# A change to a kernel

A Trainium2 kernel in Tile. Each change is traced through the code before it is run; then its result is given, and at the end why.

## The inputs

From the reference program:

~~~python
kernel_name = 'mk_seq_preln_d1_jaxref_r4_1d669d'
~~~

The reference program's inputs, by name, type and shape:

~~~text
L0_attn_x: float32 [8, 1024, 256]
L0_attn_ln_g: float32 [256]
L0_attn_ln_b: float32 [256]
L0_attn_W_in: float32 [256, 1024]
L0_attn_conv_w: float32 [512, 1, 4]
L0_attn_conv_b: float32 [512]
L0_attn_W_xproj: float32 [512, 96]
L0_attn_W_dt: float32 [64, 512]
L0_attn_b_dt: float32 [512]
L0_attn_A_log: float32 [512, 16]
L0_attn_D_param: float32 [512]
L0_attn_W_out: float32 [512, 256]
L0_ffn_Wg: float32 [256, 8]
L0_ffn_bg: float32 [8]
L0_ffn_W1: float32 [8, 256, 512]
L0_ffn_b1: float32 [8, 512]
L0_ffn_W2: float32 [8, 512, 256]
L0_ffn_b2: float32 [8, 256]
L0_ffn_gamma: float32 [256]
L0_ffn_beta: float32 [256]
~~~

## The kernel

This version passes the check below.

~~~python
from contextlib import ExitStack
import concourse.bass as bass
import concourse.tile as tile
from concourse import mybir
from concourse._compat import with_exitstack
F32 = mybir.dt.float32
F32R = mybir.dt.float32r
BF16 = mybir.dt.bfloat16
I32 = mybir.dt.int32
U32 = mybir.dt.uint32
AF = mybir.ActivationFunctionType
ALU = mybir.AluOpType
AX = mybir.AxisListType
PSUM = bass.MemoryType.PSUM
DRAM = bass.MemoryType.DRAM
B, L, DM = 8, 1024, 256
NTOK = B * L
DI = 512
NS = 16
DTR = 64
NE = 8
FF = 512
TC = 256
NCH = L // TC
NTT = NTOK // 128
EPS = 1e-5
MT = 256
NMT = (2 * NTOK + NE * (MT - 1)) // MT
RW = 260
WROW = 2308
NROW = NMT * MT
@with_exitstack
def tile_mamba_moe(
    ctx: ExitStack,
    tc: tile.TileContext,
    x, ln_g, ln_b, W_in, conv_w, conv_b, W_xproj, W_dt, b_dt, A_log, D_param, W_out,
    Wg, bg, b2, gamma, beta, wpack,
    c_ident, c_mask, c_su, c_dest, c_k33, c_desc, c_pcol, c_eidx,
    out,
):
    nc = tc.nc
    ve, se, ge, pe = nc.vector, nc.scalar, nc.gpsimd, nc.tensor
    dram = ctx.enter_context(tc.tile_pool(name="dram", bufs=1, space=DRAM))
    x1_d = dram.tile([NTOK, DM], F32, name="x1_d")
    xb_d = dram.tile([NTOK, DM], F32, name="xb_d")
    c_d = dram.tile([NS, NTOK], F32, name="c_d")
    xs_d = dram.tile([NROW, RW], F32, name="xs_d")
    o_d = dram.tile([2 * NTOK, DM], F32, name="o_d")
    keep = ctx.enter_context(tc.tile_pool(name="keep", bufs=1))
    ident = keep.tile([128, 128], F32, name="ident")
    nc.sync.dma_start(ident, c_ident)
    su = keep.tile([128, 128], F32, name="su")
    nc.sync.dma_start(su, c_su)
    ones = keep.tile([128, 128], F32, name="ones")
    ge.memset(ones, 1.0)
    mhalf = keep.tile([128, 16], F32, name="mhalf")
    ge.memset(mhalf, -0.5)
    rc = keep.tile([128, NE], F32, name="rc")
    ve.memset(rc, 0.0)
    desc = keep.tile([128, NE], F32, name="desc")
    nc.sync.dma_start(desc, c_desc)
    dest = keep.tile([128, 2, NTT], I32, name="dest")
    nc.sync.dma_start(dest, c_dest)
    eidx = keep.tile([128, NE], F32, name="eidx")
    nc.sync.dma_start(eidx, c_eidx)
    pcol = keep.tile([128, 1], F32, name="pcol")
    nc.sync.dma_start(pcol, c_pcol)
    k33 = keep.tile([128, 33], F32, name="k33")
    nc.sync.dma_start(k33, c_k33)
    alloc = keep.tile([128, NE], F32, name="alloc")
    ve.memset(alloc, 0.0)
    p0 = keep.tile([128, NE], F32, name="p0")
    ve.memset(p0, 0.0)
    tot = keep.tile([128, 1], F32, name="tot")
    ve.memset(tot, 0.0)
    pex = keep.tile([128, 1], F32, name="pex")
    ve.memset(pex, 0.0)
    def rstd(dst, var, tmp, n):
        ve.tensor_scalar(tmp, var, EPS, None, ALU.add)
        ge.tensor_tensor(dst, tmp, mhalf[:, :n], ALU.pow)
    with ExitStack() as p1:
        cst = p1.enter_context(tc.tile_pool(name="cst", bufs=1))
        wdp = p1.enter_context(tc.tile_pool(name="wdp", bufs=3, space=DRAM))
        psb = p1.enter_context(tc.tile_pool(name="psb", bufs=2, space=PSUM))
        psy = p1.enter_context(tc.tile_pool(name="psy", bufs=1, space=PSUM))
        psm = p1.enter_context(tc.tile_pool(name="psm", bufs=2, space=PSUM))
        identb = cst.tile([128, 128], BF16, name="identb")
        ve.tensor_copy(identb, ident)
        mask = cst.tile([128, 16, 4], BF16, name="mask")
        wih = cst.tile([128, 2, 2 * DI], F32R, name="wih")
        wil = cst.tile([128, 2, 2 * DI], F32R, name="wil")
        wdh = cst.tile([128, DI], F32R, name="wdh")
        wdl = cst.tile([128, DI], F32R, name="wdl")
        with tc.tile_pool(name="ld", bufs=1) as ld:
            mf = ld.tile([128, 16], F32, name="mf")
            nc.sync.dma_start(mf, c_mask)
            ve.tensor_copy(mask, mf.unsqueeze(2).broadcast_to([128, 16, 4]))
            wi = ld.tile([128, 2, 2 * DI], F32, name="wi")
            nc.sync.dma_start(wi, W_in.rearrange("(k p) f -> p k f", p=128))
            ve.tensor_copy(wih, wi)
            ve.tensor_tensor(wil, wi, wih.bitcast(F32), ALU.subtract)
            wd = ld.tile([128, DI], F32, name="wd")
            nc.sync.dma_start(wd[0:64], W_dt)
            nc.sync.dma_start(wd[64:128], W_dt)
            ve.tensor_copy(wdh, wd)
            ve.tensor_tensor(wdl, wd, wdh.bitcast(F32), ALU.subtract)
        sb1 = p1.enter_context(tc.tile_pool(name="sb1", bufs=1))
        sb2 = p1.enter_context(tc.tile_pool(name="sb2", bufs=2))
        sb3 = p1.enter_context(tc.tile_pool(name="sb3", bufs=3))
        wx = cst.tile([128, 4, 96], F32, name="wx")
        nc.sync.dma_start(wx, W_xproj.rearrange("(k p) f -> p k f", p=128))
        wo = cst.tile([128, 4, DM], F32, name="wo")
        nc.sync.dma_start(wo, W_out.rearrange("(k p) f -> p k f", p=128))
        wg = cst.tile([128, 2, NE], F32, name="wg")
        nc.sync.dma_start(wg, Wg.rearrange("(k p) f -> p k f", p=128))
        bgs = cst.tile([128, NE], F32, name="bgs")
        nc.sync.dma_start(bgs, bg.partition_broadcast(128))
        cw = cst.tile([128, 4, 4], F32, name="cw")
        nc.sync.dma_start(cw, conv_w.rearrange("(k p) o f -> p k (o f)", p=128))
        cb = cst.tile([128, 4], F32, name="cb")
        nc.sync.dma_start(cb, conv_b.rearrange("(k p) -> p k", p=128))
        bdt = cst.tile([128, 4], F32, name="bdt")
        nc.sync.dma_start(bdt, b_dt.rearrange("(k p) -> p k", p=128))
        dp = cst.tile([128, 4], F32, name="dp")
        nc.sync.dma_start(dp, D_param.rearrange("(k p) -> p k", p=128))
        lg = cst.tile([128, 2], F32, name="lg")
        nc.sync.dma_start(lg, ln_g.rearrange("(k p) -> p k", p=128))
        lb = cst.tile([128, 2], F32, name="lb")
        nc.sync.dma_start(lb, ln_b.rearrange("(k p) -> p k", p=128))
        Aneg = cst.tile([128, 4, NS], F32, name="Aneg")
        nc.sync.dma_start(Aneg, A_log.rearrange("(k p) f -> p k f", p=128))
        se.activation(Aneg, Aneg, AF.Exp)
        ve.tensor_scalar(Aneg, Aneg, -1.0, None, ALU.mult)
        st = cst.tile([128, 4, NS], F32, name="st")
        xin = cst.tile([128, 4, TC + 3], F32, name="xin")
        patt = cst.tile([128, RW], F32, name="patt")
        ve.memset(patt, 0.0)
        ve.memset(patt[:, 256:257].bitcast(I32), 2 * NTOK)
        nc.sync.dma_start(
            xs_d.rearrange("(r p) c -> p r c", p=128),
            patt.unsqueeze(1).broadcast_to([128, NROW // 128, RW]),
        )
        F = {}
        LG = {}
        def front(c):
            b, q = divmod(c, NCH)
            T0 = c * TC
            xt = sb2.tile([128, 2, DM], F32, name="xt")
            nc.sync.dma_start(xt, x[b, q * TC : (q + 1) * TC, :].rearrange("(i p) d -> p i d", p=128))
            yield
            bn = sb2.tile([128, 2, 6], F32, name="bn")
            mv = sb2.tile([128, 2, 2], F32, name="mv")
            for i in range(2):
                ve.bn_stats(bn[:, i, :], xt[:, i, :])
            for i in range(2):
                ve.bn_aggr(mv[:, i, :], bn[:, i, :])
            sc = sb2.tile([128, 6, 2], F32, name="sc")
            rstd(sc[:, 0, :], mv[:, :, 1], sc[:, 1, :], 2)
            yield
            ve.tensor_tensor(sc[:, 1, :], sc[:, 0, :], sc[:, 0, :], ALU.mult)
            ve.tensor_tensor(sc[:, 1, :], sc[:, 1, :], mv[:, :, 1], ALU.mult)
            ve.tensor_scalar(sc[:, 4, :], sc[:, 0, :], 1.0, None, ALU.add)
            ve.tensor_tensor(sc[:, 5, :], sc[:, 0, :], mv[:, :, 0], ALU.mult)
            rstd(sc[:, 2, :], sc[:, 1, :], sc[:, 3, :], 2)
            xs = sb3.tile([128, 2, DM], F32, name="xs")
            for i in range(2):
                ve.tensor_scalar(xs[:, i, :], xt[:, i, :], sc[:, 4, i : i + 1], sc[:, 5, i : i + 1], ALU.mult, ALU.subtract)
            yield
            ve.tensor_tensor(sc[:, 2, :], sc[:, 2, :], sc[:, 0, :], ALU.mult)
            for i in range(2):
                ve.tensor_scalar(xt[:, i, :], xt[:, i, :], mv[:, i, 0:1], sc[:, 2, i : i + 1], ALU.subtract, ALU.mult)
            yield
            tp = psm.tile([128, 2, TC], F32, name="pm")
            for i in range(2):
                for k in range(2):
                    pe.transpose(tp[:, k, i * 128 : (i + 1) * 128], xt[:, i, k * 128 : (k + 1) * 128], ident)
            yield
            hT = sb1.tile([128, 2, TC], F32, name="hT")
            for k in range(2):
                se.activation(hT[:, k, :], tp[:, k, :], AF.Identity, scale=lg[:, k : k + 1], bias=lb[:, k : k + 1])
            hh = sb1.tile([128, 2, TC], F32R, name="hh")
            hl = sb1.tile([128, 2, TC], F32R, name="hl")
            yield
            ve.tensor_copy(hh, hT)
            ve.tensor_tensor(hl, hT, hh.bitcast(F32), ALU.subtract)
            if q == 0:
                ve.memset(xin[:, :, 0:3], 0.0)
            else:
                ve.tensor_copy(xin[:, :, 0:3], xin[:, :, TC : TC + 3])
            yield
            usz = sb3.tile([128, 8, TC], F32, name="usz")
            u = usz[:, 0:4, :]
            pend = []
            for pr in range(4):
                pm = psm.tile([128, 2, TC], F32, name="pm")
                for j in range(2):
                    ch = (pr * 2 + j) * 128
                    n = 0
                    for k in range(2):
                        for w_, h_ in ((wil, hh), (wih, hl), (wih, hh)):
                            pe.matmul(pm[:, j, :], w_[:, k, ch : ch + 128], h_[:, k, :], start=(n == 0), stop=(n == 5))
                            n += 1
                yield
                if pr < 2:
                    se.copy(xin[:, 2 * pr : 2 * pr + 2, 3:], pm)
                else:
                    se.copy(usz[:, 2 * pr : 2 * pr + 2, :], pm)
                if pr >= 1:
                    for d in (2 * pr - 2, 2 * pr - 1) if pr < 3 else ():
                        ve.tensor_scalar(u[:, d, :], xin[:, d, 0:TC], cw[:, d, 0:1], cb[:, d : d + 1], ALU.mult, ALU.add)
                        for t in range(1, 4):
                            ve.scalar_tensor_tensor(u[:, d, :], xin[:, d, t : t + TC], cw[:, d, t : t + 1], u[:, d, :], ALU.mult, ALU.add)
            yield
            se.activation(usz, usz, AF.Silu)
            se.preload_act_table_set("natural_log_exp_and_others")
            yield
            px = psm.tile([128, 2 * TC], F32, name="pm")
            for k in range(4):
                pe.matmul(px[0:96, 0:TC], wx[:, k, :], u[:, k, :], start=(k == 0), stop=(k == 3))
            yield
            dts = sb1.tile([128, TC], F32R, name="dts")
            se.copy(dts[0:64], px[0:64, 0:TC])
            bc = sb1.tile([128, TC], F32, name="bc")
            se.copy(bc[64:96], px[64:96, 0:TC])
            nc.sync.dma_start(c_d[:, T0 : T0 + TC], bc[80:96])
            ve.tensor_tensor(dts[64:128], px[0:64, 0:TC], dts[0:64].bitcast(F32), ALU.subtract)
            yield
            delta = sb2.tile([128, 4, TC], F32, name="delta")
            w = sb1.tile([128, 4, TC], F32, name="w")
            for pr in range(2):
                pm = psm.tile([128, 2, TC], F32, name="pm")
                for j in range(2):
                    d = pr * 2 + j
                    pe.matmul(pm[:, j, :], wdl[:, d * 128 : (d + 1) * 128], dts, start=True, stop=False)
                    pe.matmul(pm[:, j, :], wdh[:, d * 128 : (d + 1) * 128], dts, start=False, stop=True)
                yield
                for j in range(2):
                    d = pr * 2 + j
                    se.activation(delta[:, d, :], pm[:, j, :], AF.Identity, bias=bdt[:, d : d + 1])
            yield
            ve.tensor_scalar(w, delta, 40.0, None, ALU.min)
            bhl = sb1.tile([128, 16, 8, 16], BF16, name="bhl")
            bq = bc[64:80].rearrange("p (k t) -> p k t", t=16)
            br = sb1.tile([128, 16, 16], F32, name="br")
            b3 = [16, 16, 3, 16]
            ve.tensor_copy(bhl[64:80, :, 0:7:3, :], bq.unsqueeze(2).broadcast_to(b3))
            ve.tensor_tensor(br[64:80], bq, bhl[64:80, :, 0, :], ALU.subtract)
            ve.tensor_copy(bhl[64:80, :, 1:8:3, :], br[64:80].unsqueeze(2).broadcast_to(b3))
            b2_ = [16, 16, 2, 16]
            ve.tensor_tensor(
                bhl[64:80, :, 2:6:3, :], br[64:80].unsqueeze(2).broadcast_to(b2_), bhl[64:80, :, 1:2, :].broadcast_to(b2_), ALU.subtract
            )
            yield
            se.activation(w, w, AF.Exp)
            se.activation(w, w, AF.Ln, bias=1.0)
            pb = psm.tile([128, 16, NS], F32, name="pm")
            for tb in range(16):
                pe.matmul(pb[:, tb, :], bhl[64:80, tb].rearrange("p c t -> p (c t)"), identb[64:80, 64:80], start=True, stop=True)
            b4 = sb2.tile([128, 16, NS], BF16, name="b4")
            yield
            ve.tensor_tensor(delta, delta, w, ALU.max)
            ge.tensor_tensor(w, delta, u, ALU.mult)
            se.copy(b4, pb)
            yield
            wt = sb1.tile([128, 3, 2, DI], BF16, name="wt")
            wr = sb1.tile([128, DI], F32, name="wr")
            w_d = wdp.tile([3, TC, DI], BF16, name="w_d")
            for i in range(2):
                pm = psm.tile([128, DI], F32, name="pm")
                for d in range(4):
                    pe.transpose(pm[:, d * 128 : (d + 1) * 128], w[:, d, i * 128 : (i + 1) * 128], ident)
                yield
                se.copy(wt[:, 0, i, :], pm)
                ve.tensor_tensor(wr, pm, wt[:, 0, i, :], ALU.subtract)
                yield
                se.copy(wt[:, 1, i, :], wr)
                ve.tensor_tensor(wt[:, 2, i, :], wr, wt[:, 1, i, :], ALU.subtract)
                for p in range(3):
                    nc.sync.dma_start(w_d[p, i * 128 : (i + 1) * 128, :], wt[:, p, i, :])
            yield
            w4 = sb2.tile([128, 16, DI], BF16, name="w4")
            for cc in range(8):
                nc.sync.dma_start(w4[16 * cc : 16 * cc + 16], w_d[cc // 3].rearrange("(k t) d -> t k d", t=16))
            F[c] = dict(u=u, sz=usz[:, 4:8, :], delta=delta, w4=w4, b4=b4, xs=xs)
            yield
        P = {}
        def pc(i):
            c, r = divmod(i, 16)
            return c, r // 4, r % 4
        def stA(i):
            c, nq, d = pc(i)
            a = sb3.tile([128, 4, TC], F32, name="a")
            for k in range(4):
                n = nq * 4 + k
                se.activation(a[:, k, :], F[c]["delta"][:, d, :], AF.Exp, scale=Aneg[:, d, n : n + 1])
            P[i] = dict(a=a)
        def stR(i):
            c, nq, d = pc(i)
            T0 = c * TC
            n0 = nq * 4
            cbc = sb2.tile([128, 4, TC], F32, name="cbc")
            nc.sync.dma_start(cbc, c_d[n0 : n0 + 4, T0 : T0 + TC].partition_broadcast(128))
            R = sb2.tile([128, 16, 16, 4], BF16, name="R")
            RS = [128, 16, 16, 4]
            ve.tensor_tensor(
                R, F[c]["b4"][:, :, n0 : n0 + 4].unsqueeze(2).broadcast_to(RS), mask.unsqueeze(1).broadcast_to(RS), ALU.mult
            )
            F[c]["R", nq] = R
            F[c]["C", nq] = cbc
        def stB(i):
            c, nq, d = pc(i)
            R = F[c]["R", nq]
            w4 = F[c]["w4"]
            pb = psb.tile([128, TC * 4], F32, name="pb")
            for tb in range(16):
                pe.matmul(
                    pb[:, tb * 64 : (tb + 1) * 64],
                    w4[:, tb, d * 128 : (d + 1) * 128],
                    R[:, tb].rearrange("p t n -> p (t n)"),
                    start=True, stop=True,
                )
            P[i]["pb"] = pb
        def stS(i):
            c, nq, d = pc(i)
            q = c % NCH
            n0 = nq * 4
            f = P[i]
            s = sb3.tile([128, 4, TC], F32, name="s")
            for k in range(4):
                init = 0.0 if q == 0 else st[:, d, n0 + k : n0 + k + 1]
                ve.tensor_tensor_scan(s[:, k, :], f["a"][:, k, :], f["pb"][:, k : TC * 4 : 4], init, ALU.mult, ALU.add)
            if q < NCH - 1:
                ve.tensor_copy(st[:, d, n0 : n0 + 4], s[:, :, TC - 1])
            p = sb3.tile([128, 4, TC], F32, name="p")
            ge.tensor_tensor(p, s, F[c]["C", nq], ALU.mult)
            f["p"] = p
        def stY(i):
            c, nq, d = pc(i)
            f = F[c]
            if nq == 0 and d == 0:
                f["ys"] = [psy.tile([128, 2, TC], F32, name=f"py{h}") for h in range(2)]
            p = P.pop(i)["p"]
            for k in range(4):
                pe.matmul(
                    f["ys"][d // 2][:, d % 2, :], ident, p[:, k, :],
                    start=(nq == 0 and k == 0 and d % 2 == 0), stop=(nq == 3 and k == 3 and d % 2 == 1),
                )
        def post(c):
            b, q = divmod(c, NCH)
            T0 = c * TC
            f = F.pop(c)
            g = sb1.tile([128, 4, TC], F32, name="g")
            for d in range(4):
                ve.scalar_tensor_tensor(g[:, d, :], f["u"][:, d, :], dp[:, d : d + 1], f["ys"][d // 2][:, d % 2, :], ALU.mult, ALU.add)
            ve.tensor_tensor(g, g, f["sz"], ALU.mult)
            yield
            po = psm.tile([128, 2, DM], F32, name="pm")
            for i in range(2):
                for d in range(4):
                    pe.matmul(po[:, i, :], g[:, d, i * 128 : (i + 1) * 128], wo[:, d, :], start=(d == 0), stop=(d == 3))
            yield
            yield
            x1 = sb2.tile([128, 2, DM], F32, name="x1")
            ve.tensor_tensor(x1, po, f["xs"], ALU.add)
            nc.sync.dma_start(x1_d[T0 : T0 + TC, :].rearrange("(i p) d -> p i d", p=128), x1)
            bn = sb2.tile([128, 2, 6], F32, name="bn2")
            mv = sb2.tile([128, 2, 2], F32, name="mv2")
            for i in range(2):
                ve.bn_stats(bn[:, i, :], x1[:, i, :])
            for i in range(2):
                ve.bn_aggr(mv[:, i, :], bn[:, i, :])
            sc = sb2.tile([128, 2, 2], F32, name="sc2")
            rstd(sc[:, 0, :], mv[:, :, 1], sc[:, 1, :], 2)
            yield
            xb = sb2.tile([128, 2, DM], F32, name="xb")
            for i in range(2):
                ve.tensor_scalar(xb[:, i, :], x1[:, i, :], mv[:, i, 0:1], sc[:, 0, i : i + 1], ALU.subtract, ALU.mult)
            nc.sync.dma_start(xb_d[T0 : T0 + TC, :].rearrange("(i p) d -> p i d", p=128), xb)
            yield
            tp = psm.tile([128, 2, TC], F32, name="pm")
            for i in range(2):
                for k in range(2):
                    pe.transpose(tp[:, k, i * 128 : (i + 1) * 128], xb[:, i, k * 128 : (k + 1) * 128], ident)
            yield
            xbT = sb1.tile([128, 2, TC], F32, name="xbT")
            se.copy(xbT, tp)
            yield
            pl = psm.tile([128, 2, NE], F32, name="pm")
            for i in range(2):
                for k in range(2):
                    pe.matmul(pl[:, i, :], xbT[:, k, i * 128 : (i + 1) * 128], wg[:, k, :], start=(k == 0), stop=(k == 1))
            yield
            yield
            if q == 0:
                LG[b] = sb2.tile([128, 8, NE], F32, name="lgt")
            ve.tensor_tensor(LG[b][:, 2 * q : 2 * q + 2, :], pl, bgs.unsqueeze(1).broadcast_to([128, 2, NE]), ALU.add)
            yield
            if q == NCH - 1:
                yield from route(b)
        def route(b):
            lgt = LG.pop(b)
            S8 = [128, 8, NE]
            O = sb1.tile([128, 2, 8, NE], F32, name="O")
            lw = sb1.tile(S8, F32, name="lw")
            t8 = sb1.tile(S8, F32, name="t8")
            mx = sb1.tile([128, 4, 8], F32, name="mx")
            db = desc.unsqueeze(1).broadcast_to(S8)
            cur = lgt
            for k in range(2):
                ve.tensor_reduce(mx[:, k, :], cur, AX.X, ALU.max)
                ve.tensor_tensor(t8, cur, mx[:, k, :].unsqueeze(2).broadcast_to(S8), ALU.is_equal)
                ve.tensor_tensor(t8, t8, db, ALU.mult)
                ve.tensor_reduce(mx[:, 2, :], t8, AX.X, ALU.max)
                ve.tensor_tensor(O[:, k], t8, mx[:, 2, :].unsqueeze(2).broadcast_to(S8), ALU.is_equal)
                if k == 0:
                    ve.tensor_scalar(t8, O[:, 0], -1.0, 1.0, ALU.mult, ALU.add)
                    ve.tensor_tensor(lw, lgt, t8, ALU.mult)
                    ve.scalar_tensor_tensor(lw, O[:, 0], -3.0e38, lw, ALU.mult, ALU.add)
                    cur = lw
            gt = sb1.tile([128, 3, 8], F32, name="gt")
            ve.tensor_tensor(gt[:, 2, :], mx[:, 1, :], mx[:, 0, :], ALU.subtract)
            se.activation(gt[:, 2, :], gt[:, 2, :], AF.Exp)
            ve.tensor_scalar(gt[:, 1, :], gt[:, 2, :], 1.0, None, ALU.add)
            ve.reciprocal(gt[:, 0, :], gt[:, 1, :])
            ve.tensor_tensor(gt[:, 1, :], gt[:, 0, :], gt[:, 2, :], ALU.mult)
            yield
            ve.tensor_tensor(t8, O[:, 0], O[:, 1], ALU.add)
            pp = psm.tile([128, 2, 8, NE], F32, name="pm")
            t8f = t8.rearrange("p i e -> p (i e)")
            pe.matmul(pp[:, 0].rearrange("p i e -> p (i e)"), su, t8f, start=True, stop=True)
            pe.matmul(pp[:, 1].rearrange("p i e -> p (i e)"), ones, t8f, start=True, stop=True)
            cs = sb1.tile([128, NE, 8], F32, name="cs")
            for e in range(NE):
                ve.tensor_tensor_scan(cs[:, e, :], ones[:, 0:8], pp[:, 1, :, e], rc[:, e : e + 1], ALU.mult, ALU.add)
            csv = cs.rearrange("p e i -> p i e")
            ve.tensor_tensor(lw, csv, pp[:, 1], ALU.subtract)
            ve.tensor_tensor(lw, lw, pp[:, 0], ALU.add)
            ve.tensor_copy(rc, cs[:, :, 7])
            yield
            pk = sb1.tile([128, NE, 33], F32, name="pk")
            v = sb1.tile([128, 8, NE], F32, name="v")
            S33 = [128, NE, 33]
            ve.tensor_tensor(pk, rc.unsqueeze(2).broadcast_to(S33), k33.unsqueeze(1).broadcast_to(S33), ALU.is_gt)
            ve.tensor_reduce(v[:, 0, :], pk, AX.X, ALU.add)
            ve.tensor_tensor(v[:, 1, :], v[:, 0, :], alloc, ALU.subtract)
            ve.tensor_tensor_scan(v[:, 2, :], ones[:, 0:NE], v[:, 1, :], tot, ALU.mult, ALU.add)
            ve.tensor_tensor(v[:, 3, :], v[:, 2, :], v[:, 1, :], ALU.subtract)
            ve.tensor_tensor(v[:, 4, :], v[:, 3, :], alloc, ALU.subtract)
            ve.tensor_scalar(v[:, 4, :], v[:, 4, :], float(MT), None, ALU.mult)
            ve.tensor_scalar(v[:, 5, :], alloc, float(MT), None, ALU.mult)
            ve.tensor_tensor(v[:, 6, :], v[:, 4, :], p0, ALU.subtract)
            O2 = sb1.tile(S8, F32, name="O2")
            ve.tensor_tensor(O2, lw, v[:, 5, :].unsqueeze(1).broadcast_to(S8), ALU.is_ge)
            ve.tensor_tensor(O2, O2, v[:, 6, :].unsqueeze(1).broadcast_to(S8), ALU.mult)
            ve.tensor_tensor(O2, O2, p0.unsqueeze(1).broadcast_to(S8), ALU.add)
            ve.tensor_tensor(lw, lw, O2, ALU.add)
            ve.tensor_scalar(v[:, 7, :], v[:, 1, :], 0.0, None, ALU.is_gt)
            ve.tensor_tensor(v[:, 7, :], v[:, 7, :], v[:, 6, :], ALU.mult)
            ve.tensor_tensor(p0, p0, v[:, 7, :], ALU.add)
            ve.tensor_copy(alloc, v[:, 0, :])
            ve.tensor_copy(tot, v[:, 2, NE - 1 : NE])
            ve.tensor_scalar(v[:, 5, :], v[:, 3, :], pcol, None, ALU.is_le)
            ve.tensor_scalar(v[:, 6, :], v[:, 2, :], pcol, None, ALU.is_gt)
            ve.tensor_tensor(v[:, 5, :], v[:, 5, :], v[:, 6, :], ALU.mult)
            ve.tensor_tensor(v[:, 5, :], v[:, 5, :], eidx, ALU.mult)
            ve.tensor_reduce(v[:, 6, 0:1], v[:, 5, :], AX.X, ALU.add)
            ve.tensor_tensor(pex, pex, v[:, 6, 0:1], ALU.add)
            pos = sb1.tile([128, 2, 8], F32, name="pos")
            for k in range(2):
                ve.tensor_tensor(t8, O[:, k], lw, ALU.mult)
                ve.tensor_reduce(pos[:, k, :], t8, AX.X, ALU.add)
            posi = sb2.tile([128, 2, 8], I32, name="posi")
            ve.tensor_copy(posi, pos)
            yield
            for i in range(8):
                row = sb2.tile([128, 2, RW], F32, name="row")
                r0 = b * L + i * 128
                for k in range(2):
                    nc.sync.dma_start(row[:, k, 0:DM], xb_d[r0 : r0 + 128, :])
                ve.memset(row[:, :, 258:260], 0.0)
                ve.tensor_copy(row[:, :, 256:257].bitcast(I32), dest[:, :, b * 8 + i : b * 8 + i + 1])
                ve.tensor_copy(row[:, :, 257:258], gt[:, 0:2, i : i + 1])
                for k in range(2):
                    ge.indirect_dma_start(
                        xs_d, bass.IndirectOffsetOnAxis(ap=posi[:, k, i : i + 1].bitcast(U32), axis=0),
                        row[:, k, :], None,
                    )
                if i % 2:
                    yield
        NC_ = B * NCH
        NP = NC_ * 16
        active = []
        def pump():
            for g_ in list(active):
                if next(g_, "end") == "end":
                    active.remove(g_)
        with tc.manual_schedule():
            for g_ in (front(0),):
                for _ in g_:
                    pass
            LEAD = 30
            for i in range(-2 - LEAD + 16, NP + 3):
                if (i + LEAD) % 16 == 0 and 1 <= (i + LEAD) // 16 < NC_:
                    active.append(front((i + LEAD) // 16))
                if 0 <= i + 2 < NP:
                    stA(i + 2)
                if 0 <= i + 1 < NP:
                    if (i + 1) % 4 == 0:
                        stR(i + 1)
                    stB(i + 1)
                if 0 <= i < NP:
                    stS(i)
                if 0 <= i - 2 < NP:
                    stY(i - 2)
                    if (i - 2) % 16 == 15:
                        active.append(post((i - 2) // 16))
                pump()
            while active:
                pump()
    with ExitStack() as p2:
        m1 = p2.enter_context(tc.tile_pool(name="m1", bufs=1))
        m2 = p2.enter_context(tc.tile_pool(name="m2", bufs=2))
        m3 = p2.enter_context(tc.tile_pool(name="m3", bufs=3))
        q1 = p2.enter_context(tc.tile_pool(name="q1", bufs=2, space=PSUM))
        gam = m1.tile([128, DM], F32, name="gam")
        nc.sync.dma_start(gam, gamma.partition_broadcast(128))
        bet = m1.tile([128, DM], F32, name="bet")
        nc.sync.dma_start(bet, beta.partition_broadcast(128))
        dg = m1.tile([128, 128], F32, name="dg")
        ve.tensor_scalar(dg, ident, pex, None, ALU.mult)
        pw = q1.tile([128, 128], F32, name="pt")
        pe.matmul(pw, ones, dg, start=True, stop=True)
        wf = m1.tile([128, 128], F32, name="wf")
        ve.tensor_scalar(wf, pw, 128.0, pcol, ALU.mult, ALU.add)
        widx = m1.tile([128, 128], I32, name="widx")
        ve.tensor_copy(widx, wf)
        for j in range(NMT):
            wpk = m2.tile([128, WROW], F32, name="wpk")
            ge.indirect_dma_start(wpk, None, wpack, bass.IndirectOffsetOnAxis(ap=widx[:, j : j + 1].bitcast(U32), axis=0))
            xs2 = m3.tile([128, 2, RW], F32, name="xs2")
            nc.sync.dma_start(xs2, xs_d[j * MT : (j + 1) * MT, :].rearrange("(h p) c -> p h c", p=128))
            whi = m2.tile([128, 2048], F32R, name="whi")
            wlo = m2.tile([128, 2048], F32R, name="wlo")
            se.copy(whi, wpk[:, 0:2048])
            ve.tensor_tensor(wlo, wpk[:, 0:2048], whi.bitcast(F32), ALU.subtract)
            pt = q1.tile([128, 2, MT], F32, name="pt")
            for h in range(2):
                for k in range(2):
                    pe.transpose(pt[:, k, h * 128 : (h + 1) * 128], xs2[:, h, k * 128 : (k + 1) * 128], ident)
            xh = m2.tile([128, 2, MT], F32R, name="xh")
            xl = m2.tile([128, 2, MT], F32R, name="xl")
            se.copy(xh, pt)
            ve.tensor_tensor(xl, pt, xh.bitcast(F32), ALU.subtract)
            hf = m2.tile([128, 4, MT], F32, name="hf")
            for f2 in range(2):
                ph = q1.tile([128, 2, MT], F32, name="ph")
                for jj in range(2):
                    fo = (f2 * 2 + jj) * 128
                    n = 0
                    for k in range(2):
                        for w_, x_ in ((wlo, xh), (whi, xl), (whi, xh)):
                            pe.matmul(ph[:, jj, :], w_[:, k * 512 + fo : k * 512 + fo + 128], x_[:, k, :], start=(n == 0), stop=(n == 5))
                            n += 1
                    se.activation(hf[:, f2 * 2 + jj, :], ph[:, jj, :], AF.Relu, bias=wpk[:, 2048 + f2 * 2 + jj : 2049 + f2 * 2 + jj])
            hhi = m2.tile([128, 4, MT], F32R, name="hhi")
            hlo = m2.tile([128, 4, MT], F32R, name="hlo")
            ve.tensor_copy(hhi, hf)
            ve.tensor_tensor(hlo, hf, hhi.bitcast(F32), ALU.subtract)
            po = q1.tile([128, 2, DM], F32, name="po")
            ob = m3.tile([128, 2, DM], F32, name="ob")
            for h in range(2):
                n = 0
                for k in range(4):
                    for h_, w_ in ((hlo, whi), (hhi, wlo), (hhi, whi)):
                        pe.matmul(po[:, h, :], h_[:, k, h * 128 : (h + 1) * 128], w_[:, 1024 + k * 256 : 1280 + k * 256], start=(n == 0), stop=(n == 11))
                        n += 1
                ve.tensor_tensor(ob[:, h, :], po[:, h, :], wpk[:, 2052:2308], ALU.add)
                ge.tensor_scalar(ob[:, h, :], ob[:, h, :], xs2[:, h, 257:258], None, ALU.mult)
                ge.indirect_dma_start(
                    o_d, bass.IndirectOffsetOnAxis(ap=xs2[:, h, 256:257].bitcast(U32), axis=0),
                    ob[:, h, :], None, bounds_check=2 * NTOK - 1, oob_is_err=False,
                )
        for i in range(NTT // 2):
            r = slice(i * 256, i * 256 + 256)
            r2 = slice(NTOK + i * 256, NTOK + i * 256 + 256)
            ld = [m2.tile([128, 2, DM], F32, name=f"ld{k}") for k in range(4)]
            for t, s_ in zip(ld, (o_d[r, :], o_d[r2, :], xb_d[r, :], x1_d[r, :])):
                nc.sync.dma_start(t, s_.rearrange("(i p) d -> p i d", p=128))
            y = m2.tile([128, 2, DM], F32, name="y")
            ve.tensor_tensor(y, ld[0], ld[1], ALU.add)
            ve.tensor_tensor(y, y, ld[2], ALU.add)
            bn = m2.tile([128, 2, 6], F32, name="bn3")
            mv = m2.tile([128, 2, 2], F32, name="mv3")
            for h in range(2):
                ve.bn_stats(bn[:, h, :], y[:, h, :])
                ve.bn_aggr(mv[:, h, :], bn[:, h, :])
            sc = m2.tile([128, 2, 2], F32, name="sc3")
            rstd(sc[:, 0, :], mv[:, :, 1], sc[:, 1, :], 2)
            for h in range(2):
                ve.tensor_scalar(y[:, h, :], y[:, h, :], mv[:, h, 0:1], sc[:, 0, h : h + 1], ALU.subtract, ALU.mult)
            S2 = [128, 2, DM]
            ge.tensor_tensor(y, y, gam.unsqueeze(1).broadcast_to(S2), ALU.mult)
            ge.tensor_tensor(ld[3], ld[3], bet.unsqueeze(1).broadcast_to(S2), ALU.add)
            ve.tensor_tensor(y, y, ld[3], ALU.add)
            nc.sync.dma_start(out.rearrange("b l d -> (b l) d")[r, :].rearrange("(i p) d -> p i d", p=128), y)
_NAMES = {
    "x": "L0_attn_x", "ln_g": "L0_attn_ln_g", "ln_b": "L0_attn_ln_b", "W_in": "L0_attn_W_in",
    "conv_w": "L0_attn_conv_w", "conv_b": "L0_attn_conv_b", "W_xproj": "L0_attn_W_xproj",
    "W_dt": "L0_attn_W_dt", "b_dt": "L0_attn_b_dt", "A_log": "L0_attn_A_log",
    "D_param": "L0_attn_D_param", "W_out": "L0_attn_W_out", "Wg": "L0_ffn_Wg", "bg": "L0_ffn_bg",
    "b2": "L0_ffn_b2", "gamma": "L0_ffn_gamma", "beta": "L0_ffn_beta",
}
def kernel(**inputs):
    import numpy as np
    import concourse.bacc as bacc
    from concourse.bass_utils import run_bass_kernel_spmd
    arrs = {k: np.ascontiguousarray(inputs[v]) for k, v in _NAMES.items()}
    W1 = np.asarray(inputs["L0_ffn_W1"]).reshape(NE, 2, 128, FF).transpose(0, 2, 1, 3).reshape(NE, 128, 1024)
    W2 = np.asarray(inputs["L0_ffn_W2"]).reshape(NE, 4, 128, DM).transpose(0, 2, 1, 3).reshape(NE, 128, 1024)
    b1 = np.asarray(inputs["L0_ffn_b1"]).reshape(NE, 4, 128).transpose(0, 2, 1)
    b2r = np.broadcast_to(np.asarray(inputs["L0_ffn_b2"])[:, None, :], (NE, 128, DM))
    arrs["wpack"] = np.ascontiguousarray(np.concatenate([W1, W2, b1, b2r], axis=2).reshape(NE * 128, WROW))
    f = np.float32
    p = np.arange(128)
    arrs["c_ident"] = np.eye(128, dtype=f)
    arrs["c_mask"] = (p[:, None] % 16 == np.arange(16)[None, :]).astype(f)
    arrs["c_su"] = (p[:, None] < p[None, :]).astype(f)
    tok = np.arange(NTT)[None, :] * 128 + p[:, None]
    arrs["c_dest"] = np.stack([tok, tok + NTOK], axis=1).astype(np.int32)
    arrs["c_k33"] = np.broadcast_to(np.arange(33, dtype=f) * MT, (128, 33)).copy()
    arrs["c_desc"] = np.broadcast_to(NE - np.arange(NE, dtype=f), (128, NE)).copy()
    arrs["c_pcol"] = p[:, None].astype(f)
    arrs["c_eidx"] = np.broadcast_to(np.arange(NE, dtype=f), (128, NE)).copy()
    nc = bacc.Bacc("TRN2", target_bir_lowering=False, num_devices=1)
    feed, args = {}, {}
    for k, a in arrs.items():
        feed["in_" + k] = a
        args[k] = nc.dram_tensor("in_" + k, a.shape, mybir.dt.from_np(a.dtype), kind="ExternalInput").ap()
    args["out"] = nc.dram_tensor("out_0_dram", (B, L, DM), F32, kind="ExternalOutput").ap()
    with tile.TileContext(nc) as tc:
        tile_mamba_moe(tc, **args)
    r = run_bass_kernel_spmd(nc, [feed], core_ids=[0])
    return r.results[0]["out_0_dram"]
~~~

## The check

Each version is built for the chip and then run in the instruction-level simulator with its race detector on. The run must end, and the outputs must be finite and agree with the reference within bounds. A version can fail by a data race, a semaphore race, a deadlock, NaN or inf, wrong values, a read of memory that it has not written, or a refusal by the build. The simulator fills memory that was never written with NaN and refuses most reads of bytes that still belong to an earlier tile. Tile gives a tile its slot at its first write; tiles of one tag take their slots in the order in which the code first writes them, while other ready work may be reordered; a deadlock over slots is found when the kernel is built. The race detector takes semaphore waits and drains, with what follows from them, as order. Queue order serves between TensorE's matmuls and transposes, except in the row-tile case below; on another engine it does not order a compute instruction's write after an earlier compute instruction's read, whatever the distance. It also counts as data races, when nothing orders them, two engines on one PSUM bank and 32-partition quadrant, reads included; two matmuls from different row tiles of one tiling mode into one bank and quadrant; and two Pool instructions in which different Q7 cores both read or both write the same 16 partitions, the cores being counted from each operand's start partition. A wait on an engine's compute instruction covers its earlier compute instructions. Most reads of SBUF or PSUM bytes last written under another tensor's name are refused, padding included.

## Change 1, to the kernel above

~~~diff
--- before.py
+++ after.py
@@ -86,27 +86,28 @@
         psm = p1.enter_context(tc.tile_pool(name="psm", bufs=2, space=PSUM))
         identb = cst.tile([128, 128], BF16, name="identb")
         ve.tensor_copy(identb, ident)
-        mask = cst.tile([128, 16, 4], BF16, name="mask")
-        wih = cst.tile([128, 2, 2 * DI], F32R, name="wih")
-        wil = cst.tile([128, 2, 2 * DI], F32R, name="wil")
-        wdh = cst.tile([128, DI], F32R, name="wdh")
-        wdl = cst.tile([128, DI], F32R, name="wdl")
+        wi = cst.tile([128, 2, 2 * DI], F32, name="wi")
+        nc.sync.dma_start(wi, W_in.rearrange("(k p) f -> p k f", p=128))
+        wd = cst.tile([64, DI], F32, name="wd")
+        nc.sync.dma_start(wd, W_dt)
+        RZ = 128 * 4096
+        rz = [dram.tile([RZ + 256], BF16, name=f"rz{k}") for k in range(3)]
         with tc.tile_pool(name="ld", bufs=1) as ld:
-            mf = ld.tile([128, 16], F32, name="mf")
-            nc.sync.dma_start(mf, c_mask)
-            ve.tensor_copy(mask, mf.unsqueeze(2).broadcast_to([128, 16, 4]))
-            wi = ld.tile([128, 2, 2 * DI], F32, name="wi")
-            nc.sync.dma_start(wi, W_in.rearrange("(k p) f -> p k f", p=128))
-            ve.tensor_copy(wih, wi)
-            ve.tensor_tensor(wil, wi, wih.bitcast(F32), ALU.subtract)
-            wd = ld.tile([128, DI], F32, name="wd")
-            nc.sync.dma_start(wd[0:64], W_dt)
-            nc.sync.dma_start(wd[64:128], W_dt)
-            ve.tensor_copy(wdh, wd)
-            ve.tensor_tensor(wdl, wd, wdh.bitcast(F32), ALU.subtract)
+            zt = ld.tile([128, 16 * 256], BF16, name="zt")
+            ge.memset(zt, 0.0)
+            for k in range(3):
+                nc.sync.dma_start(rz[k][0:RZ].rearrange("(p a) -> p a", a=4096), zt)
+            patt = ld.tile([128, RW], F32, name="patt")
+            ve.memset(patt, 0.0)
+            ve.memset(patt[:, 256:257].bitcast(I32), 2 * NTOK)
+            nc.sync.dma_start(
+                xs_d.rearrange("(r p) c -> p r c", p=128),
+                patt.unsqueeze(1).broadcast_to([128, NROW // 128, RW]),
+            )
         sb1 = p1.enter_context(tc.tile_pool(name="sb1", bufs=1))
         sb2 = p1.enter_context(tc.tile_pool(name="sb2", bufs=2))
         sb3 = p1.enter_context(tc.tile_pool(name="sb3", bufs=3))
+        sba = p1.enter_context(tc.tile_pool(name="sba", bufs=5))
         wx = cst.tile([128, 4, 96], F32, name="wx")
         nc.sync.dma_start(wx, W_xproj.rearrange("(k p) f -> p k f", p=128))
         wo = cst.tile([128, 4, DM], F32, name="wo")
@@ -132,16 +133,18 @@
         se.activation(Aneg, Aneg, AF.Exp)
         ve.tensor_scalar(Aneg, Aneg, -1.0, None, ALU.mult)
         st = cst.tile([128, 4, NS], F32, name="st")
+        cwd = cst.tile([128, 16, 128], F32, name="cwd")
+        dgd = cst.tile([128, 4, 128], F32, name="dgd")
+        for d in range(4):
+            ve.tensor_scalar(dgd[:, d, :], ident, dp[:, d : d + 1], None, ALU.mult)
+            for t in range(4):
+                ve.tensor_scalar(cwd[:, d * 4 + t, :], ident, cw[:, d, t : t + 1], None, ALU.mult)
         xin = cst.tile([128, 4, TC + 3], F32, name="xin")
-        patt = cst.tile([128, RW], F32, name="patt")
-        ve.memset(patt, 0.0)
-        ve.memset(patt[:, 256:257].bitcast(I32), 2 * NTOK)
-        nc.sync.dma_start(
-            xs_d.rearrange("(r p) c -> p r c", p=128),
-            patt.unsqueeze(1).broadcast_to([128, NROW // 128, RW]),
-        )
         F = {}
         LG = {}
+        def rz_diag(k, cc):
+            v = rz[k][cc * 65536 : cc * 65536 + 16 * 4112].rearrange("(t r) -> t r", r=4112)
+            return v[:, 0:4096].rearrange("t (k z) -> t k z", z=256)[:, :, 0:NS]
         def front(c):
             b, q = divmod(c, NCH)
             T0 = c * TC
@@ -178,11 +181,6 @@
             hT = sb1.tile([128, 2, TC], F32, name="hT")
             for k in range(2):
                 se.activation(hT[:, k, :], tp[:, k, :], AF.Identity, scale=lg[:, k : k + 1], bias=lb[:, k : k + 1])
-            hh = sb1.tile([128, 2, TC], F32R, name="hh")
-            hl = sb1.tile([128, 2, TC], F32R, name="hl")
-            yield
-            ve.tensor_copy(hh, hT)
-            ve.tensor_tensor(hl, hT, hh.bitcast(F32), ALU.subtract)
             if q == 0:
                 ve.memset(xin[:, :, 0:3], 0.0)
             else:
@@ -190,40 +188,40 @@
             yield
             usz = sb3.tile([128, 8, TC], F32, name="usz")
             u = usz[:, 0:4, :]
-            pend = []
             for pr in range(4):
                 pm = psm.tile([128, 2, TC], F32, name="pm")
                 for j in range(2):
                     ch = (pr * 2 + j) * 128
-                    n = 0
                     for k in range(2):
-                        for w_, h_ in ((wil, hh), (wih, hl), (wih, hh)):
-                            pe.matmul(pm[:, j, :], w_[:, k, ch : ch + 128], h_[:, k, :], start=(n == 0), stop=(n == 5))
-                            n += 1
+                        pe.matmul(pm[:, j, :], wi[:, k, ch : ch + 128], hT[:, k, :], start=(k == 0), stop=(k == 1))
                 yield
                 if pr < 2:
                     se.copy(xin[:, 2 * pr : 2 * pr + 2, 3:], pm)
                 else:
                     se.copy(usz[:, 2 * pr : 2 * pr + 2, :], pm)
-                if pr >= 1:
-                    for d in (2 * pr - 2, 2 * pr - 1) if pr < 3 else ():
-                        ve.tensor_scalar(u[:, d, :], xin[:, d, 0:TC], cw[:, d, 0:1], cb[:, d : d + 1], ALU.mult, ALU.add)
-                        for t in range(1, 4):
-                            ve.scalar_tensor_tensor(u[:, d, :], xin[:, d, t : t + TC], cw[:, d, t : t + 1], u[:, d, :], ALU.mult, ALU.add)
-            yield
-            se.activation(usz, usz, AF.Silu)
+            cpm = []
+            for pr in range(2):
+                pm = psm.tile([128, 2, TC], F32, name="pm")
+                for j in range(2):
+                    d = pr * 2 + j
+                    for t in range(4):
+                        pe.matmul(pm[:, j, :], cwd[:, d * 4 + t, :], xin[:, d, t : t + TC], start=(t == 0), stop=(t == 3))
+                cpm.append(pm)
+                yield
+            for d in range(4):
+                se.activation(u[:, d, :], cpm[d // 2][:, d % 2, :], AF.Silu, bias=cb[:, d : d + 1])
+            se.activation(usz[:, 4:8, :], usz[:, 4:8, :], AF.Silu)
             se.preload_act_table_set("natural_log_exp_and_others")
             yield
             px = psm.tile([128, 2 * TC], F32, name="pm")
             for k in range(4):
                 pe.matmul(px[0:96, 0:TC], wx[:, k, :], u[:, k, :], start=(k == 0), stop=(k == 3))
             yield
-            dts = sb1.tile([128, TC], F32R, name="dts")
-            se.copy(dts[0:64], px[0:64, 0:TC])
+            dts = sb1.tile([64, TC], F32, name="dts")
+            se.copy(dts, px[0:64, 0:TC])
             bc = sb1.tile([128, TC], F32, name="bc")
             se.copy(bc[64:96], px[64:96, 0:TC])
             nc.sync.dma_start(c_d[:, T0 : T0 + TC], bc[80:96])
-            ve.tensor_tensor(dts[64:128], px[0:64, 0:TC], dts[0:64].bitcast(F32), ALU.subtract)
             yield
             delta = sb2.tile([128, 4, TC], F32, name="delta")
             w = sb1.tile([128, 4, TC], F32, name="w")
@@ -231,8 +229,7 @@
                 pm = psm.tile([128, 2, TC], F32, name="pm")
                 for j in range(2):
                     d = pr * 2 + j
-                    pe.matmul(pm[:, j, :], wdl[:, d * 128 : (d + 1) * 128], dts, start=True, stop=False)
-                    pe.matmul(pm[:, j, :], wdh[:, d * 128 : (d + 1) * 128], dts, start=False, stop=True)
+                    pe.matmul(pm[:, j, :], wd[:, d * 128 : (d + 1) * 128], dts, start=True, stop=True)
                 yield
                 for j in range(2):
                     d = pr * 2 + j
@@ -262,7 +259,8 @@
             ge.tensor_tensor(w, delta, u, ALU.mult)
             se.copy(b4, pb)
             yield
-            wt = sb1.tile([128, 3, 2, DI], BF16, name="wt")
+            for cc in range(8):
+                nc.sync.dma_start(rz_diag(c % 3, cc), b4[16 * cc : 16 * cc + 16])
             wr = sb1.tile([128, DI], F32, name="wr")
             w_d = wdp.tile([3, TC, DI], BF16, name="w_d")
             for i in range(2):
@@ -270,18 +268,21 @@
                 for d in range(4):
                     pe.transpose(pm[:, d * 128 : (d + 1) * 128], w[:, d, i * 128 : (i + 1) * 128], ident)
                 yield
-                se.copy(wt[:, 0, i, :], pm)
-                ve.tensor_tensor(wr, pm, wt[:, 0, i, :], ALU.subtract)
+                wt = sb1.tile([128, 3, DI], BF16, name="wt")
+                se.copy(wt[:, 0, :], pm)
+                ve.tensor_tensor(wr, pm, wt[:, 0, :], ALU.subtract)
                 yield
-                se.copy(wt[:, 1, i, :], wr)
-                ve.tensor_tensor(wt[:, 2, i, :], wr, wt[:, 1, i, :], ALU.subtract)
+                se.copy(wt[:, 1, :], wr)
+                ve.tensor_tensor(wt[:, 2, :], wr, wt[:, 1, :], ALU.subtract)
                 for p in range(3):
-                    nc.sync.dma_start(w_d[p, i * 128 : (i + 1) * 128, :], wt[:, p, i, :])
+                    nc.sync.dma_start(w_d[p, i * 128 : (i + 1) * 128, :], wt[:, p, :])
             yield
             w4 = sb2.tile([128, 16, DI], BF16, name="w4")
             for cc in range(8):
                 nc.sync.dma_start(w4[16 * cc : 16 * cc + 16], w_d[cc // 3].rearrange("(k t) d -> t k d", t=16))
-            F[c] = dict(u=u, sz=usz[:, 4:8, :], delta=delta, w4=w4, b4=b4, xs=xs)
+            R = sb2.tile([128, 16, 16, 16], BF16, name="R")
+            nc.sync.dma_start(R.rearrange("p a b c -> p (a b c)"), rz[c % 3][0:RZ].rearrange("(p a) -> p a", a=4096))
+            F[c] = dict(R=R, u=u, sz=usz[:, 4:8, :], delta=delta, w4=w4, b4=b4, xs=xs)
             yield
         P = {}
         def pc(i):
@@ -289,7 +290,7 @@
             return c, r // 4, r % 4
         def stA(i):
             c, nq, d = pc(i)
-            a = sb3.tile([128, 4, TC], F32, name="a")
+            a = sba.tile([128, 4, TC], F32, name="a")
             for k in range(4):
                 n = nq * 4 + k
                 se.activation(a[:, k, :], F[c]["delta"][:, d, :], AF.Exp, scale=Aneg[:, d, n : n + 1])
@@ -300,23 +301,17 @@
             n0 = nq * 4
             cbc = sb2.tile([128, 4, TC], F32, name="cbc")
             nc.sync.dma_start(cbc, c_d[n0 : n0 + 4, T0 : T0 + TC].partition_broadcast(128))
-            R = sb2.tile([128, 16, 16, 4], BF16, name="R")
-            RS = [128, 16, 16, 4]
-            ve.tensor_tensor(
-                R, F[c]["b4"][:, :, n0 : n0 + 4].unsqueeze(2).broadcast_to(RS), mask.unsqueeze(1).broadcast_to(RS), ALU.mult
-            )
-            F[c]["R", nq] = R
             F[c]["C", nq] = cbc
         def stB(i):
             c, nq, d = pc(i)
-            R = F[c]["R", nq]
+            R = F[c]["R"]
             w4 = F[c]["w4"]
             pb = psb.tile([128, TC * 4], F32, name="pb")
             for tb in range(16):
                 pe.matmul(
                     pb[:, tb * 64 : (tb + 1) * 64],
                     w4[:, tb, d * 128 : (d + 1) * 128],
-                    R[:, tb].rearrange("p t n -> p (t n)"),
+                    R[:, tb, :, nq * 4 : nq * 4 + 4],
                     start=True, stop=True,
                 )
             P[i]["pb"] = pb
@@ -329,30 +324,49 @@
             for k in range(4):
                 init = 0.0 if q == 0 else st[:, d, n0 + k : n0 + k + 1]
                 ve.tensor_tensor_scan(s[:, k, :], f["a"][:, k, :], f["pb"][:, k : TC * 4 : 4], init, ALU.mult, ALU.add)
-            if q < NCH - 1:
-                ve.tensor_copy(st[:, d, n0 : n0 + 4], s[:, :, TC - 1])
-            p = sb3.tile([128, 4, TC], F32, name="p")
+            p = f["a"]
             ge.tensor_tensor(p, s, F[c]["C", nq], ALU.mult)
             f["p"] = p
+            f["s"] = s
+        def stC(i):
+            c, nq, d = pc(i)
+            if c % NCH < NCH - 1:
+                se.copy(st[:, d, nq * 4 : nq * 4 + 4], P[i]["s"][:, :, TC - 1])
         def stY(i):
             c, nq, d = pc(i)
             f = F[c]
             if nq == 0 and d == 0:
-                f["ys"] = [psy.tile([128, 2, TC], F32, name=f"py{h}") for h in range(2)]
+                f["ys"] = [psy.tile([128, DI], F32, name=f"py{h}") for h in range(2)]
             p = P.pop(i)["p"]
-            for k in range(4):
-                pe.matmul(
-                    f["ys"][d // 2][:, d % 2, :], ident, p[:, k, :],
-                    start=(nq == 0 and k == 0 and d % 2 == 0), stop=(nq == 3 and k == 3 and d % 2 == 1),
-                )
+            for h in range(2):
+                for k in range(4):
+                    pe.matmul(
+                        f["ys"][h][:, d * 128 : (d + 1) * 128], p[:, k, h * 128 : (h + 1) * 128], ident,
+                        start=(nq == 0 and k == 0 and d == 0), stop=(nq == 3 and k == 3 and d == 3), is_transpose=True,
+                    )
         def post(c):
             b, q = divmod(c, NCH)
             T0 = c * TC
             f = F.pop(c)
+            ysb = sb1.tile([128, 2, DI], F32, name="ysb")
+            for h in range(2):
+                se.copy(ysb[:, h, :], f["ys"][h])
+            yield
             g = sb1.tile([128, 4, TC], F32, name="g")
-            for d in range(4):
-                ve.scalar_tensor_tensor(g[:, d, :], f["u"][:, d, :], dp[:, d : d + 1], f["ys"][d // 2][:, d % 2, :], ALU.mult, ALU.add)
-            ve.tensor_tensor(g, g, f["sz"], ALU.mult)
+            for hp in range(2):
+                pg = psm.tile([128, 2, TC], F32, name="pm")
+                for j in range(2):
+                    d = hp * 2 + j
+                    pe.matmul(pg[:, j, :], dgd[:, d, :], f["u"][:, d, :], start=(j == 0), stop=False)
+                for j in range(2):
+                    d = hp * 2 + j
+                    for h in range(2):
+                        pe.matmul(
+                            pg[:, j, h * 128 : (h + 1) * 128], ysb[:, h, d * 128 : (d + 1) * 128], ident,
+                            start=False, stop=(j == 1 and h == 1), is_transpose=True,
+                        )
+                yield
+                ve.tensor_tensor(g[:, 2 * hp : 2 * hp + 2, :], pg, f["sz"][:, 2 * hp : 2 * hp + 2, :], ALU.mult)
             yield
             po = psm.tile([128, 2, DM], F32, name="pm")
             for i in range(2):
@@ -360,7 +374,7 @@
                     pe.matmul(po[:, i, :], g[:, d, i * 128 : (i + 1) * 128], wo[:, d, :], start=(d == 0), stop=(d == 3))
             yield
             yield
-            x1 = sb2.tile([128, 2, DM], F32, name="x1")
+            x1 = sb1.tile([128, 2, DM], F32, name="x1")
             ve.tensor_tensor(x1, po, f["xs"], ALU.add)
             nc.sync.dma_start(x1_d[T0 : T0 + TC, :].rearrange("(i p) d -> p i d", p=128), x1)
             bn = sb2.tile([128, 2, 6], F32, name="bn2")
@@ -372,7 +386,7 @@
             sc = sb2.tile([128, 2, 2], F32, name="sc2")
             rstd(sc[:, 0, :], mv[:, :, 1], sc[:, 1, :], 2)
             yield
-            xb = sb2.tile([128, 2, DM], F32, name="xb")
+            xb = sb1.tile([128, 2, DM], F32, name="xb")
             for i in range(2):
                 ve.tensor_scalar(xb[:, i, :], x1[:, i, :], mv[:, i, 0:1], sc[:, 0, i : i + 1], ALU.subtract, ALU.mult)
             nc.sync.dma_start(xb_d[T0 : T0 + TC, :].rearrange("(i p) d -> p i d", p=128), xb)
@@ -510,6 +524,8 @@
                     stB(i + 1)
                 if 0 <= i < NP:
                     stS(i)
+                if 0 <= i - 1 < NP:
+                    stC(i - 1)
                 if 0 <= i - 2 < NP:
                     stY(i - 2)
                     if (i - 2) % 16 == 15:
~~~

### Trace

1. Hunks in order.
- Setup: `wih/wil/wdh/wdl/mask` go. `wi` (8192 B) and `wd` `[64, DI]` enter `cst`. DRAM `rz0..2` of RZ+256 BF16 are zeroed from `zt`, and `patt` moves into `ld`. A new pool `sba` has bufs=5.
- `cwd` and `dgd` diagonals, and `rz_diag`.
- `front`: the `hh/hl` yield goes, `W_in` becomes plain F32 matmuls, and the conv moves to PE with two `pm` tiles in `cpm`. `dts` becomes 64 rows, `wt` is per i, and `R` is loaded by DMA from `rz[c % 3]`.
- `stA/stR/stB/stS/stC`: `a` moves to `sba`, `p` reuses `a`, R is sliced, and the state copy goes to ACT.
- `stY/post`: accumulating transposes into `py0/py1`, then `ysb`, `pg`, and `x1/xb` in `sb1`. The number of yields before `x1` changes.
- Driver: `stC(i - 1)`.

2. Does `rz_diag` hit the diagonal? For p = 16cc+t, R's element (p, tb, t, n) sits at p*4096 + tb*256 + t*16 + n = cc*65536 + t*4112 + tb*256 + n. That is what the view gives. For cc=7 the slice ends at 458752+65792 = 524544 = RZ+256, in bounds. The largest offset touched in a block is 15*4112+15*256+15 = 65535, so the tail pad is neither written nor read. The read `rz[c % 3][0:RZ]` covers only zeroed or diagonal bytes. Reuse by chunk c+3 rewrites the same positions, ordered through the DRAM tile's dependencies. Closed.

3. SBUF space, in bytes per partition.
- keep: 2528.
- cst: 256+8192+2048+1536+4096+320 (small ones)+512+8192+2048+4160 = 31360.
- sb1: 2048+1024+1024+4096+4096+1024+2048+3072+4096+4096+2048*3+3136 = 35904.
- sb2: 2 × (2048+160+4096+512+16384+8192+4096+128+256+64+2080) = 76032.
- sb3: 3 × (2048+8192+4096) = 43008.
- sba: 20480.
- The total is 209312 against about 208 KiB. It fits with about 3,500 to spare. PSUM takes 4+2+2 = 8 banks.

4. Arithmetic of the new PE work. The conv is `cwd[:, d*4+t, :]` times `xin[:, d, t : t+TC]`, summed over t, with bias `cb` in the Silu: the same formula. In `stY`, `p[:, k, h*128...]` as stationary against `ident` gives [token, channel]. `start` comes only at nq=0, k=0, d=0, and clears the bank. The other d columns find clear bits and overwrite, then accumulate. The Trainium skill's PSUM page says 1- and 2-byte transposes never accumulate; these are fp32, for which that page found the bits set. In `pg`, `start=(j == 0)` clears the bank, j=1 overwrites, and the transposes then add. The values look right.

5. `R[:, tb, :, nq*4 : nq*4+4]` is 128×16×4 against an output of 128×64: 64 elements on both sides. Whether the builder wants equal ranks is not printed. No finding.

6. Slots of `a`: at `stA(i+2)` the tiles i-2..i+1 are live, and the new one is the fifth of five. `s(i)` reuses s(i-3), whose last reader `stC(i-3)` was written at iteration i-2. Both close.

7. Pump times. Inside `tc.manual_schedule()` the code order is the queue order. `front(c)` enters at i = 16c-30. Its new segments are 4 tp, 6..9 W_in, 10 and 11 `cpm`, 12 Silu, 13 px, 15/16 dt, 19 pb, 21/23 transposes, 26 `F[c]`. Segment 26 falls at i = 16c-4, before `stA(16c)` at 16c-2. Closed.

8. Can the two `psm` slots lock, with `cpm` holding both? `cpm[1]` is written at i≡13 (mod 16). The tile two before it is the last W_in `pm`, read at i≡12. Other writes do come ahead of the read of an earlier `pm` tile. One is segment 21 at i≡7, ahead of `post`'s `po` read in the same pump. Another is `cpm[0]` at i≡12, ahead of the `pl` read at i≡13. Those are PE writes, and the reads named are DVE's. The DVE work in between, `stS(i)`, takes only `pb(i)` directly from PE, issued before the preceding pump. No cycle closes here.

9. `psy` has one slot for each of `py0` and `py1`: `post` copies `f["ys"]` at i≡1 and the next `py` write is at i≡2. Closed. `usz(c)` is first written in segment 6, i = 16c-24. The last read of usz(c-3) is the second `f["sz"]` multiply in `post(c-3)`, segment 3, i = 16c-28. Closed.

10. Question: does `xs`, also in `sb3` (three slots), still free in time? Its write is in `front` segment 2, `ve.tensor_scalar(xs[:, i, :], ...)`, at i = 16c-28. Its only reader is `ve.tensor_tensor(x1, po, f["xs"], ALU.add)` in `post`. `post(c-3)` enters when i-2 = 16(c-3)+15, so at i = 16c-31.
- Before the change its segments were 0 `g`, 1 `po`, 2 empty, 3 `x1`. `x1` was at 16c-28, and `post`, appended one iteration earlier than `front(c)`, ran first in that pump. The read just preceded the write.
- Now they are 0 `ysb`, 1 `pg` hp=0, 2 multiply and `pg` hp=1, 3 multiply, 4 `po`, 5 empty, 6 `x1`. `x1` is at 16c-25, three pumps after the write.

11. First trip, c=3. `post(0)` enters at i=17 and `front(3)` at i=18. At i=20, segment 2 of `front(3)` writes xs(3). xs(0), xs(1) and xs(2) occupy all three slots, and none has been read: post(0)'s `x1` comes at i=23, and posts 1 and 2 are later. The slot for xs(3) needs the DVE read of xs(0), which sits later in the same DVE queue than the write waiting for it. VectorE is strict FIFO by the Trainium skill's tensor engine page. Unlike step 8, writer and reader are on one engine, so the wait can never be met.

12. Is there an escape? `xs(3)` cannot be written later, because the manual schedule fixes the order, and `sb3` still has bufs=3. Nothing frees xs(0) earlier: `F.pop(c)` is only Python bookkeeping, and `x1` really reads the tile. This cycle is met on every schedule.

13. Remaining places. `x1` and `xb` with one slot: successive posts are 16 pumps apart, and their readers fall within a few segments, apart from DMAs. `wt` with one slot: its DMAs precede the next tile's write. `b4` is now released by the `rz` DMAs. Nothing further stands out.

14. Weighing: values, bounds and space hold. The fault is the `xs` slot cycle from step 11, created by three extra yields in `post` before `x1` while the front's timing for `xs` is unchanged. It should be met while the kernel is built, as a deadlock over slots, before any data can be judged. The forecast is a deadlock; the residual doubt is the operand rank in step 5.

Verdict before the run: it deadlocks (chance of passing: 5 in 100).

### Result

The version deadlocked.

~~~text
DeadlockException: Deadlock detected!
Tile xs_1501 (needed by I-1502, InstTensorScalarPtr from kernel.py::170) is waiting for a slot of tag 'xs' (without tag= or offset=, a tile's tag is its name) of pool 'sb3' (bufs=3); all of that tag's slots are held by xs_208, xs_388, xs_699.
Tile pb_1578 (needed by I-1579, InstMatmult from kernel.py::311) is waiting for a slot of tag 'pb' (without tag= or offset=, a tile's tag is its name) of pool 'psb' (bufs=2); all of that tag's slots are held by pb_1455, pb_1509.
If the tiles on a line above must be live at the same time, raise bufs= for their tag or give some of them another tag.
  line 656, in kernel: with tile.TileContext(nc) as tc:
~~~

## Trying a fix

Step 11 found it: xs_1501 is xs(3), and xs_208, xs_388 and xs_699 fill all three slots of tag `xs` in `sb3`. The pb_1578 wait on pb_1455 and pb_1509 follows from the stopped VectorE queue. A fourth `xs` slot lets the write precede the read; `usz` and `s` need none.

~~~diff
--- before.py
+++ after.py
@@ -109,4 +109,5 @@
         sb3 = p1.enter_context(tc.tile_pool(name="sb3", bufs=3))
         sba = p1.enter_context(tc.tile_pool(name="sba", bufs=5))
+        sbx = p1.enter_context(tc.tile_pool(name="sbx", bufs=4))
         wx = cst.tile([128, 4, 96], F32, name="wx")
         nc.sync.dma_start(wx, W_xproj.rearrange("(k p) f -> p k f", p=128))
@@ -166,5 +167,5 @@
             ve.tensor_tensor(sc[:, 5, :], sc[:, 0, :], mv[:, :, 0], ALU.mult)
             rstd(sc[:, 2, :], sc[:, 1, :], sc[:, 3, :], 2)
-            xs = sb3.tile([128, 2, DM], F32, name="xs")
+            xs = sbx.tile([128, 2, DM], F32, name="xs")
             for i in range(2):
                 ve.tensor_scalar(xs[:, i, :], xt[:, i, :], sc[:, 4, i : i + 1], sc[:, 5, i : i + 1], ALU.mult, ALU.subtract)
~~~

With four slots, xs(c) at i = 16c-28 needs only the read of xs(c-4), at i = 16c-41. The extra slot adds 2048 bytes, so the total becomes 211360 of about 212,800. The `pm` order, recounted with `post` and `route` interleaved, shows no cycle. What remains is whatever the deadlock hid: the accumulating fp32 transposes, the operand rank in `stB`, or the DRAM diagonal. These weigh less than the closed cycle. Chance of passing: 82 in 100.

The patched version passed the check.

The run confirms that the fourth `xs` slot removes the deadlock, and that the accumulating fp32 transposes, the `R` operand and the diagonal in DRAM pass the check; it was not run on a chip. The patch cures the fault and keeps all of change 1. It gives up 2048 bytes per partition, leaving about 1,500. Another place to mend is the count of yields before `x1` in `post`.

## Why change 1 failed

The deciding rule is the message's, that a tile waits while all slots of its tag are held, together with this: under `tc.manual_schedule()` the instruction that would free one, if it is written later on the same engine, cannot move ahead of the waiting write. What protected the lines before was order inside one pump: `post`, appended one iteration before `front`, issued its read of `xs` just before the write. The build stops while ordering instructions, so no program exists.

The trace in hindsight. The forecast of a deadlock was right, and by the real cause; steps 10 and 11 decided it.

Step 9 is false in one place: "`usz(c)` is first written in segment 6, i = 16c-24". Segment 6 only issues matmuls into `pm`; the first two pairs are copied to `xin`. The first write of `usz` is the copy for pr=2, in segment 9, i = 16c-21. Its conclusion stands, with more room after the read at 16c-28.

Step 5 left the rank of the `R` operand open; the patched version keeps that line and passes, so the builder accepts it.

To carry over. When yields are added to or removed from a hand-scheduled generator, recount, for every tile whose reads or first write move against those of another generator, the pump of its last read against the pump in which its slot is next written. Where that read and that write are on the same in-order engine, the read must come first in its queue.
